# A change to a kernel

A Trainium2 kernel in raw Bass. Each change is traced through the code before it is run; then its result is given, and at the end why.

## The inputs

The reference program's inputs, by name, type and shape:

~~~text
x: float32 [4, 256, 256]
itok_BxS_13_99985: int32 [4, 256]
ctx_2048: float32 [4, 256, 256]
L0_attn_Wq: float32 [256, 256]
L0_attn_Wk: float32 [256, 256]
L0_attn_Wv: float32 [256, 256]
L0_attn_Wo: float32 [256, 256]
L0_attn_Wg1: float32 [256, 16]
L0_attn_Wg2: float32 [16, 256]
L0_attn_norm_weight: float32 [256]
L0_ffn_conv_w: float32 [256, 2]
L0_ffn_Wq: float32 [256, 128]
L0_ffn_Wk: float32 [256, 128]
L0_ffn_Wv: float32 [256, 256]
L0_ffn_Wg: float32 [256, 256]
L0_ffn_router_w: float32 [16, 16, 2]
L0_ffn_Wout: float32 [256, 256]
~~~

## The kernel

This version passes the check below. Parts that the changes do not touch are left out, as marked.

~~~python
from contextlib import ExitStack
import numpy as np
import concourse.bass as bass
from concourse import mybir
ALU = mybir.AluOpType
ACT = mybir.ActivationFunctionType
AX = mybir.AxisListType
F32 = mybir.dt.float32
I32 = mybir.dt.int32
P = 128
B, S, D = 4, 256, 256
TILES = B * S // P
KT = D // P
H, HD = 16, 16
HK = 8
L = B
E = 4
VOCAB = 12500
PER_EXPERT = VOCAB // E
LN_EPS, RMS_EPS = 1e-5, 1e-6
C_IDENT = 0
C_CAUSAL = C_IDENT + P
C_ROPE = C_CAUSAL + P
# ... lines 24 to 30 stand in the diff
C_END = C_SLOT + P
SLOTS = 7
ITEMS = [(0, 2), (2, 4), (4, 6), (6, 7)]
GROUPS = [(0, 0, 2), (0, 2, 4), (1, 0, 2), (1, 2, 3), (1, 3, 4)]
LATE = len(GROUPS) - 2
def shape_constants():
    c = np.zeros((P, C_END), np.float32)
    p = np.arange(P)
# ... lines 39 to 47 stand in the diff
        ang = (positions.astype(np.float32)[:, None] * theta[None, :]).astype(np.float64)
        cos, sin = np.cos(ang), np.sin(ang)
        return np.stack([np.concatenate([cos, cos], -1), np.concatenate([-sin, sin], -1)], 1)
    for half in range(2):
        c[:, C_ROPE + half * 2 * HD:C_ROPE + (half + 1) * 2 * HD] = rope(p + P * half, HD).reshape(P, -1)
# ... lines 53 to 61 left out
def decoder_block(nc, x, tokens, ctx, wq, wk, wv, wo, wg1, wg2, norm_w, conv_w, fwq, fwk, fwv, fwg, router, fwout,
                  consts, out):
    stack = ExitStack()
    with stack:
        def sb(name, shape, dt=F32):
            return stack.enter_context(nc.sbuf_tensor(name, shape, dt))
        bank = [stack.enter_context(nc.psum_tensor(f"bank{i}", [P, 512], F32)) for i in range(8)]
        made = {}
        def S_(name):
            if name not in made:
                made[name] = stack.enter_context(nc.semaphore(name))
            return made[name]
        con = sb("con", [P, C_END])
        x_sb = sb("x_sb", [P, TILES, D])
# ... lines 76 to 84 stand in the diff
        ctxT = sb("ctxT", [P, E, KT, D])
        slot_w = sb("slot_w", [P, SLOTS, KT, D])
# ... lines 87 to 97 left out
        before = sb("before", [P, 2, E - 1, SLOTS])
# ... lines 99 to 106 left out
        gate = sb("gate", [P, TILES, D])
        qk = sb("qk", [P, 2, 2 * D])
        rcos = sb("rcos", [P, 2, 2 * D])
        rsin = sb("rsin", [P, 2, 2 * D])
# ... lines 111 to 117 stand in the diff
        og = sb("og", [P, 4, D])
# ... lines 119 to 130 left out
        xs = sb("xs", [P, SLOTS, D])
        xsT = sb("xsT", [P, 2, KT, 2, P])
        zsil = rcos
        aT = rsin[:, :, :].rearrange("p b (s f n) -> p b s f n", s=2, f=KT)
        ys = qkr
        yg = sb("yg", [P, L, D])
# ... lines 137 to 143 stand in the diff
        ys_d = [nc.dram_tensor(f"ys_d{c}", (SLOTS * P, D), F32) for c in range(2)]
# ... lines 145 to 147 left out
        after = qx[:, :, :, :, :].rearrange("p b k h n -> p (b k h n)")
# ... lines 149 to 178 left out
        ident = con[:, C_IDENT:C_IDENT + P]
        causal = con[:, C_CAUSAL:C_CAUSAL + P]
        rope_c = con[:, C_ROPE:C_ROPE + 4 * HD].rearrange("p (f c d) -> p f c d", f=2, c=2)
        decay = con[:, C_DECAY:C_DECAY + 2 * H].rearrange("p (c h) -> p c h", c=2)
        rope2 = con[:, C_ROPE2:C_ROPE2 + L * 2 * HK].rearrange("p (l c d) -> p l c d", l=L, c=2)
# ... lines 184 to 189 stand in the diff
            return ap.rearrange("p (h e) -> p h e", e=e)
        def two(ap):
# ... lines 192 to 197 stand in the diff
            return 7 if j >= L and j % 2 else 2
# ... lines 199 to 206 left out
        def _(eng):
            eng.dma_start(con[:, :], consts).then_inc(S_("consts_in"), 16)
            for g in range(TILES // 2):
                if g == 1:
                    eng.dma_start(w_v[:, :, :], rows(wv)).then_inc(S_("wv_in"), 16)
# ... lines 212 to 214 left out
            eng.dma_start(w_o[:, :, :], rows(wo)).then_inc(S_("wo_in"), 16)
            eng.dma_start(ctx_sb[:, :, :, :], ctx.rearrange("e (k p) d -> p e k d", p=P)).then_inc(S_("ctx_in"), 16)
            eng.dma_start(f_w1[:, :, 0:128], rows(fwq)).then_inc(S_("f_in"), 16)
            eng.dma_start(f_w1[:, :, 384:512], rows(fwk)).then_inc(S_("f_in"), 16)
            eng.dma_start(f_w1[:, :, 128:384], rows(fwv)).then_inc(S_("f_in"), 16)
            eng.dma_start(f_w2[:, :, 0:D], rows(fwg)).then_inc(S_("f_in"), 16)
            eng.dma_start(f_out[:, :, :], rows(fwout)).then_inc(S_("f_in"), 16)
            eng.dma_start(cw[:, :, :], rows(conv_w)).then_inc(S_("f_in"), 16)
            eng.dma_start(rt[:, :, :, :].rearrange("p h e r -> p (h e r)"),
                          router.rearrange("h e r -> (h e r)").partition_broadcast(P)).then_inc(S_("f_in"), 16)
# ... lines 225 to 267 stand in the diff
                    for qk_ in range(2):
                        eng.tensor_tensor(
                            heads(rope_tab[:, half, cs, qk_ * D:(qk_ + 1) * D]),
                            rope_c[:, half, cs, :].unsqueeze(1).to_broadcast([P, H, HD]),
                            decay[:, qk_, :].unsqueeze(2).to_broadcast([P, H, HD]),
                            ALU.mult).then_inc(S_("rope_tab"), 1)
            def sine_part(i):
                eng.wait_ge(S_("rope_tab"), 4 * (i // L + 1))
                if i >= 2:
                    eng.wait_ge(S_("roped"), i - 1)
# ... lines 278 to 320 left out
            def ln_scale(n, i):
                ln_rstd(n, i)
                eng.wait_ge(S_(f"ln{n}_rstd"), 2 * i + 2)
                eng.tensor_scalar(shift[:, n, i:i + 1], agg[:, n, i, 0:1], rstd[:, n, i:i + 1], -1.0,
                                  ALU.mult, ALU.mult).then_inc(S_(f"ln{n}_shift"), 1)
# ... lines 326 to 490 left out
            root_of_last(3)
# ... lines 492 to 501 stand in the diff
               .then_inc(S_("tok_in"), 16)
            def silu_qk(i):
                eng.wait_ge(S_("qk_made"), i + 1)
                if i >= 2:
                    eng.wait_ge(S_("roped"), i - 1)
                eng.activation(qk[:, i % 2, :], bank[0][:, :], ACT.Silu).then_inc(S_("qk_silu"), 1)
            def copy_v(i):
# ... lines 509 to 511 left out
                if i >= 3:
                    eng.wait_ge(S_("o_made"), 4 * (i - 2))
                    eng.wait_ge(S_("state_made"), min(i - 2, L))
                eng.activation(v_sb[:, i % 3, :, 0:HD], heads(bank[1][:, 0:D]), ACT.Copy).then_inc(S_("v_copied"), 1)
            def expand_q(i):
                eng.wait_ge(S_("qkT_made"), i + 1)
                if i >= 2:
                    eng.wait_ge(S_("scores_made"), 4 * (i - 1))
                    eng.wait_ge(S_("o_made"), 4 * (i - 1))
# ... lines 521 to 531 stand in the diff
                    eng.wait_ge(S_("o_ms"), i - 1)
                eng.activation(osq[:, i % 2, :], og[:, i % 4, :], ACT.Square).then_inc(S_("o_squared"), 1)
            def scale1(i):
                eng.wait_ge(S_("ln0_shift"), i + 1)
                eng.activation(h1[:, i, :], x1[:, i % 2, :], ACT.Identity, bias=shift[:, 0, i:i + 1],
                               scale=rstd[:, 0, i:i + 1]).then_inc(S_("h1_done"), 1)
# ... lines 538 to 541 left out
            def copy_ctxT(n):
                eng.wait_ge(S_("ctxT_made"), n + 1)
                eng.activation(ctxT[:, n, :, :], bank[3 + n % 2][:, :].rearrange("p (k d) -> p k d", k=KT), ACT.Copy)\
                   .then_inc(S_("ctxT_copied"), 1)
            def copy_oT(i):
# ... lines 547 to 549 left out
                eng.activation(oT[:, i % 2, :], bank[5][:, :], ACT.Copy).then_inc(S_("oT_copied"), 1)
            def copy_onT(i):
                eng.wait_ge(S_("onT_made"), i + 1)
# ... lines 553 to 561 stand in the diff
                if i == 0:
                    for n in range(E):
                        copy_ctxT(n)
                if i + 1 < TILES:
# ... lines 566 to 576 left out
            def copy_xsT(n):
                s0, s1 = ITEMS[n % len(ITEMS)]
                eng.wait_ge(S_("xsT_made"), n + 1)
                if n >= 2:
                    eng.wait_ge(S_("z_made"), n - 1)
                eng.activation(xsT[:, n % 2, :, 0:s1 - s0, :],
                               bank[7][:, :].rearrange("p (k s n) -> p k s n", k=KT, s=2)[:, :, 0:s1 - s0, :], ACT.Copy)\
                   .then_inc(S_("xsT_copied"), 1)
            def silu_z(n):
                s0, s1 = ITEMS[n % len(ITEMS)]
# ... lines 587 to 592 stand in the diff
                s0, s1 = ITEMS[n % len(ITEMS)]
# ... lines 594 to 600 stand in the diff
                              ys[:, n % 2, 0:(s1 - s0) * D].rearrange("p (s d) -> p s d", d=D))\
                   .then_inc(S_(f"ys_stored{n % len(ITEMS)}"), 16)
# ... lines 603 to 612 left out
            def copy_step(j):
                l, c = j % L, j // L
                eng.wait_ge(S_("f2_made"), j + 1)
                eng.activation(fd[:, c, l, :], bank[5][:, D:D + H], ACT.Copy).then_inc(S_("d_copied"), 1)
# ... lines 617 to 625 left out
                eng.activation(fv[:, c, l, :], bank[6][:, P:3 * P], ACT.Copy).then_inc(S_("fv_copied"), 1)
# ... lines 627 to 649 left out
            def step_in(j):
                silu_conv(j)
                if j % L < L - 1:
# ... lines 653 to 673 stand in the diff
            copy_ctxT(0)
# ... lines 675 to 716 left out
            scale1(3)
            copy_oT(6)
# ... lines 719 to 742 stand in the diff
            silu_z(4)
            scale2(0)
            copy_xsT(5)
# ... lines 746 to 799 left out
            finish(6)
# ... lines 801 to 815 stand in the diff
                ins.then_inc(S_("dve_chain"), 1)
                eng.wait_ge(S_("dve_chain"), chain[0])
            def mark_experts():
# ... lines 819 to 826 left out
                eng.tensor_copy(onehot[:, :, :, E - 1], ge[:, :, :, E - 2]).then_inc(S_("onehot"), 1)
            def place_tokens():
# ... lines 829 to 848 left out
                eng.tensor_copy(slot_e[:, :, :], slot_f[:, :, :]).then_inc(S_("slots_known"), 1)
            def inverse_root(dst, src, n, scale, eps, done):
# ... lines 851 to 853 left out
                for step in range(3):
                    link(eng.scalar_tensor_tensor(out=a, in0=v, scalar=-0.5, in1=dst, op0=ALU.mult, op1=ALU.mult))
                    link(eng.tensor_tensor(a, a, dst, ALU.mult))
                    last = eng.scalar_tensor_tensor(out=dst, in0=a, scalar=1.5, in1=dst, op0=ALU.add, op1=ALU.mult)
                    if step < 2:
                        link(last)
                last.then_inc(S_(done), 1)
# ... lines 861 to 865 left out
            def rope_add(i):
                eng.wait_ge(S_("cosine"), i + 1)
                eng.wait_ge(S_("sine"), 2 * i + 2)
                if i >= 2:
                    eng.wait_ge(S_("qkT_made"), i - 1)
                    eng.wait_ge(S_("kT_made"), i - 1)
                    eng.wait_ge(S_("state_made"), min(i - 1, L))
                eng.tensor_tensor(qkr[:, i % 2, :], rcos[:, i % 2, :], rsin[:, i % 2, :], ALU.add)\
                   .then_inc(S_("roped"), 1)
            def mask_scores(i, g):
                eng.wait_ge(S_("scores_made"), 4 * i + g + 1)
                if i >= 2:
                    eng.wait_ge(S_("o_made"), 4 * (i - 1))
                eng.tensor_tensor(probs[:, i % 2, 4 * g:4 * g + 4, :],
                                  bank[3 + g % 2][:, :].rearrange("p (h n) -> p h n", h=4),
# ... lines 881 to 896 stand in the diff
                eng.wait_ge(S_("o_squared"), i + 1)
                if i >= 4 and i % 2 == 0:
                    eng.wait_ge(S_("o_rstd"), i // 2 - 1)
                eng.tensor_reduce(oms[:, i // 2 % 2, i % 2, :], heads(osq[:, i % 2, :]), AX.X, ALU.add)\
# ... lines 901 to 912 left out
            def residual1(i):
                eng.wait_ge(S_("wo_made"), i + 1)
                if i >= 2:
                    eng.wait_ge(S_("h1_done"), i - 1)
                eng.tensor_tensor(x1[:, i % 2, :], bank[6][:, D:2 * D], x_sb[:, i, :], ALU.add)\
                   .then_inc(S_("ln0_sum"), 1)
                ln_stats(0, i, x1[:, i % 2, :])
# ... lines 920 to 927 left out
            def centre_values(k):
                eng.wait_ge(S_("wd"), KT)
                link(eng.tensor_reduce(wv_sum[:, k, :], heads(f_w1[:, k, 128:384]), AX.X, ALU.add))
                eng.scalar_tensor_tensor(out=heads(f_w1[:, k, 128:384]),
                                         in0=wv_sum[:, k, :].unsqueeze(2).to_broadcast([P, H, HD]),
                                         scalar=-1.0 / HD, in1=heads(f_w1[:, k, 128:384]),
                                         op0=ALU.mult, op1=ALU.add).then_inc(S_("wv_centred"), 1)
# ... lines 935 to 958 left out
            def activate(n):
                s0, s1 = ITEMS[n % len(ITEMS)]
# ... lines 961 to 1002 left out
            def pair_weights(g):
# ... lines 1004 to 1013 left out
                eng.tensor_tensor(wg, sm, coef[:, 0:n * H].rearrange("p (l h) -> p l h", l=n).unsqueeze(2)
                                  .to_broadcast([P, n, l1, H]), ALU.mult).then_inc(S_("weights"), 1)
            def weigh_pairs(g):
# ... lines 1017 to 1021 left out
                for l in range(l0, l1):
                    a, b = pair(l), pair(l + 1)
                    eng.tensor_tensor(amat[:, a * H:b * H].rearrange("p (m h) -> p m h", h=H),
                                      dots[:, a * H:b * H].rearrange("p (m h) -> p m h", h=H),
                                      wg[:, l - l0, 0:l + 1, :], ALU.mult).then_inc(S_("amat"), 1)
# ... lines 1027 to 1069 left out
            def residual3(g):
                c, l0, l1 = GROUPS[g]
                eng.wait_ge(S_("fout_made"), L * c + l1)
                for l in range(l0, l1):
                    j = L * c + l
                    if j >= 4:
                        eng.wait_ge(S_("out_done"), j - 3)
                    eng.tensor_tensor(x3[:, j % 4, :], bank[4][:, (l - l0) * D:(l - l0 + 1) * D], h2[:, j, :],
# ... lines 1078 to 1087 stand in the diff
            copy_xT(4)
            copy_xT(5)
# ... lines 1090 to 1168 left out
            residual1(4)
            gate_o(7)
# ... lines 1171 to 1181 stand in the diff
            activate(4)
# ... lines 1183 to 1239 left out
        def _(eng):
            def transpose2(dst, src):
                for k in range(KT):
                    last = eng.transpose(dst[:, k * P:(k + 1) * P], src[:, k * P:(k + 1) * P], ident)
                return last
            def project(dst, lhsT, w):
# ... lines 1246 to 1257 stand in the diff
                eng.wait_ge(S_(f"x_in{t // 2}"), 16)
# ... lines 1259 to 1271 stand in the diff
                else:
                    eng.wait_ge(S_("qk_silu"), i)
                eng.wait_ge(S_("xT_copied"), max(i, 1) + 1)
                project(bank[0][:, :], xT[:, :, i * P:(i + 1) * P], w_qk[:, :, :]).then_inc(S_("qk_made"), 1)
            def proj_v(i):
# ... lines 1277 to 1280 left out
                if i >= 3:
# ... lines 1282 to 1306 stand in the diff
            def scores(i, f):
                eng.wait_ge(S_("q_expanded"), 4 * i + 4)
                eng.wait_ge(S_("kT_copied"), i + 1)
                for half in range(2):
                    done = 4 * i + 2 * f + half
                    if done >= 2:
# ... lines 1313 to 1320 stand in the diff
                if g == 0:
# ... lines 1322 to 1338 stand in the diff
                                      probs[:, i % 2, h, :], start=(i < L), stop=True)
                last.then_inc(S_("o_made"), 1)
            def make_state(i):
# ... lines 1342 to 1349 stand in the diff
                eng.wait_ge(S_("oT_copied"), i + 1)
                eng.wait_ge(S_("v_copied"), min(i + 3, TILES))
                if i:
                    eng.wait_ge(S_("gated"), i)
                for g in range(4):
                    last = eng.transpose(bank[1][:, g * P:(g + 1) * P], oT[:, i % 2, g * P:(g + 1) * P], ident)
                last.then_inc(S_("o_back"), 1)
# ... lines 1357 to 1364 stand in the diff
                    for r in range(KT):
                        last = eng.transpose(bank[3 + n % 2][:, k * D + r * P:k * D + (r + 1) * P],
                                             ctx_sb[:, n, r, k * P:(k + 1) * P], ident)
                last.then_inc(S_("ctxT_made"), 1)
            def rank_tokens():
# ... lines 1370 to 1373 left out
                eng.wait_ge(S_("xT_copied"), TILES)
# ... lines 1375 to 1377 left out
                for b in range(B):
                    last = eng.matmul(bank[6][:, n:n + m], ones[:, :], flat[:, b * m:(b + 1) * m],
                                      start=(b == 0), stop=(b == B - 1))
                last.then_inc(S_("ranked"), 1)
# ... lines 1382 to 1404 left out
            def transpose_on(i):
                eng.wait_ge(S_("o_normed"), i + 1)
                if i:
                    eng.wait_ge(S_("ln0_sum"), i)
                else:
                    eng.wait_ge(S_("pos"), 1)
                transpose2(bank[6], on[:, i % 2, :]).then_inc(S_("onT_made"), 1)
            def project_o(i):
                if i == 0:
                    eng.wait_ge(S_("wo_scaled"), 2)
                eng.wait_ge(S_("onT_copied"), i + 1)
                project(bank[6][:, D:2 * D], onT[:, i % 2, :, :], w_o[:, :, :]).then_inc(S_("wo_made"), 1)
            def turn_slots(n):
                c, m = n // len(ITEMS), n % len(ITEMS)
                s0, s1 = ITEMS[m]
                eng.wait_ge(S_(f"xs_in{m}"), 16 * (c + 1))
                if n:
                    eng.wait_ge(S_("xsT_copied"), n)
                else:
                    eng.wait_ge(S_("kT_copied"), TILES)
                for q in range(s0, s1):
                    for k in range(KT):
                        a = (2 * k + q - s0) * P
                        last = eng.transpose(bank[7][:, a:a + P], xs[:, q, k * P:(k + 1) * P], ident)
                last.then_inc(S_("xsT_made"), 1)
            def slots_up(n):
# ... lines 1431 to 1438 stand in the diff
                    eng.wait_ge(S_(f"slot_w{q}"), 16 * (c + 1))
                    for f in range(KT):
                        a = (2 * (q - s0) + f) * P
                        for k in range(KT):
                            last = eng.matmul(bank[0][:, a:a + P], slot_w[:, q, k, f * P:(f + 1) * P],
                                              xsT[:, n % 2, k, q - s0, :], start=(k == 0), stop=(k == KT - 1))
                last.then_inc(S_("z_made"), 1)
            def slots_down(n):
# ... lines 1447 to 1459 stand in the diff
                eng.wait_ge(S_("h2_done"), j + 1)
                if j == 0:
                    eng.wait_ge(S_("q_expanded"), 4 * TILES)
                elif j <= L:
# ... lines 1464 to 1466 left out
                else:
                    eng.wait_ge(S_("conv"), 2 * (j - 1))
                    eng.wait_ge(S_("prev"), prev_of(j - 1))
                    if j == L + 1:
                        eng.wait_ge(S_("xsT_copied"), 2 * len(ITEMS))
                transpose2(bank[h2_bank(j)], h2[:, j, :]).then_inc(S_("h2T_made"), 1)
            def project_step(j):
# ... lines 1474 to 1477 left out
                else:
                    eng.wait_ge(S_("turned"), 4 * KT * 3)
                    eng.wait_ge(S_("wd"), 2)
                    eng.wait_ge(S_("oT_copied"), TILES)
                n = D + H + (P if l < 3 else 0)
                project(bank[5][:, 0:n], uT[:, j % 2, :, :], f_w2[:, :, 0:n]).then_inc(S_("f2_made"), 1)
                if j:
                    eng.wait_ge(S_("fv_copied"), j)
                else:
                    eng.wait_ge(S_("wv_centred"), 2)
                    eng.wait_ge(S_("ln0_sum"), TILES)
                project(bank[6][:, :], uT[:, j % 2, :, :], f_w1[:, :, :]).then_inc(S_("f1_made"), 1)
                if l < 2:
# ... lines 1491 to 1493 left out
                    elif j == L:
                        eng.wait_ge(S_("activated"), 2 * len(ITEMS))
# ... lines 1496 to 1499 left out
            def transpose_f(g):
# ... lines 1501 to 1504 left out
                else:
                    eng.wait_ge(S_("gated"), TILES)
# ... lines 1507 to 1509 left out
            def project_out(g):
# ... lines 1511 to 1513 left out
                    eng.wait_ge(S_("ln2_sum"), L * c + l0)
# ... lines 1515 to 1550 stand in the diff
            turn_q(2)
# ... lines 1552 to 1638 left out
            attend(7, 2)
# ... lines 1640 to 1661 stand in the diff
            slots_up(4)
            turn_slots(5)
            transpose_h2(0)
            slots_down(4)
# ... lines 1666 to 1701 left out
def kernel(**inputs):
# ... lines 1703 to 1708 left out
    for name in _INS:
        a = _np.ascontiguousarray(inputs[name])
        arrays[f"in_{name}"] = a
        args.append(nc.dram_tensor(f"in_{name}", a.shape, _mybir.dt.from_np(a.dtype), kind="ExternalInput").ap())
    c = shape_constants()
    arrays["shape_constants"] = c
    args.append(nc.dram_tensor("shape_constants", c.shape, _mybir.dt.float32, kind="ExternalInput").ap())
    args.append(nc.dram_tensor("out", (B, S, D), _mybir.dt.float32, kind="ExternalOutput").ap())
# ... lines 1717 to 1719 left out
~~~

## The check

Each version is built for the chip and then run in the instruction-level simulator with its race detector on. The run must end, and the outputs must be finite and agree with the reference within bounds. A version can fail by a data race, a semaphore race, a deadlock, NaN or inf, wrong values, a read of memory that it has not written, or a refusal by the build. The simulator fills memory that was never written with NaN and refuses most reads of bytes that still belong to an earlier tile.

## Change 1, to the kernel above

~~~diff
--- before.py
+++ after.py
@@ -24,7 +24,7 @@
 C_DECAY = C_ROPE + 2 * 2 * HD
 C_HEAD = C_DECAY + 2 * H
 C_CHUNK = C_HEAD + 4
-C_ROPE2 = C_CHUNK + 2 * KT
+C_ROPE2 = C_CHUNK + H
 C_TRIL = C_ROPE2 + L * 2 * HK
 C_POW = C_TRIL + L * L * H
 C_SLOT = C_POW + 1
@@ -39,9 +39,8 @@
     c[:, C_IDENT:C_IDENT + P] = np.eye(P)
     c[:, C_CAUSAL:C_CAUSAL + P] = p[None, :] >= p[:, None]
     slope = 2.0 ** (-8.0 * (np.arange(H) + 1.0) / H)
-    for f in range(KT):
-        for half in range(2):
-            c[:, C_CHUNK + 2 * f + half] = np.exp(-slope * P)[f * (H // KT) + p // HD] * (p // 64 == half)
+    for h in range(H):
+        c[:, C_CHUNK + h] = np.exp(-slope * P)[h] * (p // HD == h % (H // KT))
     def rope(positions, dim):
         half = dim // 2
         theta = (np.float32(10000.0) ** (-2.0 * np.arange(half, dtype=np.float32) / np.float32(dim))).astype(np.float32)
@@ -76,9 +75,9 @@
         xT = sb("xT", [P, KT, B * S])
         w_qk = sb("w_qk", [P, KT, 2 * D])
         w_v = sb("w_v", [P, KT, D])
-        w_g1 = sb("w_g1", [P, KT, HD])
-        w_g2 = sb("w_g2", [HD, D])
-        w_g = sb("w_g", [P, KT, D])
+        w_g1 = sb("w_g1", [P, KT, 32])
+        w_g2 = sb("w_g2", [64, D])
+        xg = sb("xg", [64, 2, 2, P])
         w_o = sb("w_o", [P, KT, D])
         nw = sb("nw", [P, KT])
         ctx_sb = sb("ctx_sb", [P, E, KT, D])
@@ -111,7 +110,8 @@
         qkr = sb("qkr", [P, 2, 2 * D])
         v_sb = sb("v_sb", [P, 3, H, 32])
         qx = sb("qx", [P, 2, KT, 4, P])
-        kT = sb("kT", [P, 2, KT, P])
+        qp = sb("qp", [P, 2, KT, P])
+        kT = sb("kT", [P, 3, KT, P])
         probs = sb("probs", [P, 2, H, P])
         state = sb("state", [P, B, KT, D])
         oT = sb("oT", [P, 2, 512])
@@ -137,7 +137,6 @@
         spare = yg[:, :, :].rearrange("p l n -> p (l n)")
         rt = spare[:, 0:512].rearrange("p (h e r) -> p h e r", h=H, r=2)
         wk_sin = spare[:, 512:768].rearrange("p (k n) -> p k n", k=KT)
-        w_g1T = spare[0:HD, 768:1024]
         rdiff = sb("rdiff", [P, D])
         wv_sum = sb("wv_sum", [P, KT, H])
         xs_d = [nc.dram_tensor(f"xs_d{c}", (SLOTS * P, D), F32) for c in range(2)]
@@ -184,6 +183,7 @@
         tril = con[:, C_TRIL:C_TRIL + L * L * H].rearrange("p (l m h) -> p l m h", l=L, m=L)
         half_neg = con[:, C_POW:C_POW + 1]
         count = con[:, C_SLOT:C_SLOT + P]
+        chunk = con[:, C_CHUNK:C_CHUNK + H]
         def rows(w):
             return w.rearrange("(k p) n -> p k n", p=P)
         def heads(ap, e=HD):
@@ -192,6 +192,8 @@
             return ap.rearrange("p (k n) -> p k n", k=KT)
         def x_bank(t):
             return t if t < 2 else 6 + t % 2
+        def y_bank(n):
+            return 3 if n >= len(ITEMS) else 0
         def pool_pairs(l):
             return (l + 1) // 2
         def h2_bank(j):
@@ -225,43 +227,62 @@
             eng.wait_ge(S_("zeros"), 2)
             for c in range(2):
                 eng.dma_start(xs_d[c][:, :].rearrange("(s q) d -> q s d", q=P), xs[:, :, :]).then_inc(S_("xs_zeroed"), 16)
+            chosen = []
             def expert_of(c, s):
                 return eng.value_load(slot_e[0:1, c, s:s + 1], min_val=0, max_val=E - 1)
             def fetch_expert(s, e):
                 eng.dma_start(slot_w[:, s, :, :], ctxT[:, bass.ds(e, 1), :, :].rearrange("p o k n -> p (o k) n"))\
                    .then_inc(S_(f"slot_w{s}"), 16)
-            def load_slots(c, m):
-                s0, s1 = ITEMS[m]
-                eng.wait_ge(S_(f"scattered{c}"), 16 * L)
-                if c:
-                    eng.wait_ge(S_("xsT_made"), m + 1)
-                eng.dma_start(xs[:, s0:s1, :], xs_d[c][s0 * P:s1 * P, :].rearrange("(s q) d -> q s d", q=P))\
-                   .then_inc(S_(f"xs_in{m}"), 16)
-            eng.wait_ge(S_("slots_known"), 1)
-            eng.wait_ge(S_("ctxT_copied"), E)
-            for s in range(SLOTS):
+            def fetch_first(s):
+                if s == 0:
+                    eng.wait_ge(S_("slots_known"), 1)
+                    eng.wait_ge(S_("ctxT_copied"), E)
                 fetch_expert(s, expert_of(0, s))
-            for m in range(len(ITEMS)):
-                load_slots(0, m)
-            chosen = [expert_of(1, s) for s in range(SLOTS)]
-            for m in range(len(ITEMS)):
-                if m == len(ITEMS) - 1:
-                    for k in range(len(ITEMS)):
-                        load_slots(1, k)
+            def choose_second():
+                eng.wait_ge(S_("slots_known"), 1)
+                for s in range(SLOTS):
+                    chosen.append(expert_of(1, s))
+            def fetch_second(m):
                 eng.wait_ge(S_("y_made"), m + 1)
                 for s in range(*ITEMS[m]):
                     fetch_expert(s, chosen[s])
-            for j in range(TILES):
+            def load_first(m):
+                s0, s1 = ITEMS[m]
+                eng.wait_ge(S_("scattered0"), 16 * L)
+                eng.dma_start(xs[:, s0:s1, :], xs_d[0][s0 * P:s1 * P, :].rearrange("(s q) d -> q s d", q=P))\
+                   .then_inc(S_(f"xs_in{m}"), 16)
+            def load_second(m):
+                s0, s1 = ITEMS[m]
+                eng.wait_ge(S_("scattered1"), 16 * L)
+                eng.wait_ge(S_("xsT_made"), m + 1)
+                eng.dma_start(xs[:, s0:s1, :], xs_d[1][s0 * P:s1 * P, :].rearrange("(s q) d -> q s d", q=P))\
+                   .then_inc(S_(f"xs_in{m}"), 16)
+            def store_out(j):
                 c, b = j // L, j % L
                 eng.wait_ge(S_("out_done"), j + 1)
                 eng.dma_start(out[b, c * P:(c + 1) * P, :], y[:, j, :]).then_inc(S_("stored"), 16)
+            for s in range(SLOTS):
+                fetch_first(s)
+            for m in range(len(ITEMS)):
+                load_first(m)
+            choose_second()
+            for m in range(len(ITEMS) - 1):
+                fetch_second(m)
+            for m in range(len(ITEMS)):
+                load_second(m)
+            fetch_second(len(ITEMS) - 1)
+            for j in range(TILES):
+                store_out(j)
             eng.wait_ge(S_("stored"), 16 * TILES)
         @block.gpsimd
         def _(eng):
             def clear():
+                eng.memset(w_g1[:, :, :], 0.0).then_inc(S_("wg_zeros"), 1)
+                eng.memset(w_g2[:, :], 0.0).then_inc(S_("wg_zeros"), 1)
                 eng.memset(v_sb[:, :, :, :], 0.0).then_inc(S_("zeros"), 1)
                 eng.memset(xs[:, :, :], 0.0).then_inc(S_("zeros"), 1)
                 eng.memset(ones[:, :], 1.0).then_inc(S_("ones"), 1)
+                eng.memset(state[:, :, :, :], 0.0).then_inc(S_("state_zeros"), 1)
             def rope_table(half):
                 eng.wait_ge(S_("consts_in"), 16)
                 for cs in range(2):
@@ -492,10 +513,12 @@
             root_of_last(4)
         @block.scalar
         def _(eng):
-            eng.dma_start(w_g1[:, :, :], rows(wg1)).then_inc(S_("wg1_in"), 16)
-            eng.dma_start(w_g2[:, :], wg2).then_inc(S_("wg2_in"), 16)
             eng.dma_start(w_qk[:, :, 0:D], rows(wq)).then_inc(S_("wqk_in"), 16)
             eng.dma_start(w_qk[:, :, D:2 * D], rows(wk)).then_inc(S_("wqk_in"), 16)
+            eng.wait_ge(S_("wg_zeros"), 2)
+            eng.dma_start(w_g1[:, :, 0:HD], rows(wg1), allow_slow_non_contiguous=True).then_inc(S_("wg1_in"), 16)
+            for half in range(2):
+                eng.dma_start(w_g2[32 * half:32 * half + HD, :], wg2).then_inc(S_("wg2_in"), 16)
             eng.dma_start(nw[:, :], norm_w.rearrange("(k p) -> p k", p=P), allow_slow_non_contiguous=True)\
                .then_inc(S_("wo_in"), 16)
             eng.dma_start(tok_c[:, :, :], tokens.rearrange("b (c p) -> p b c", p=P), allow_slow_non_contiguous=True)\
@@ -521,11 +544,13 @@
                 for n in range(4):
                     eng.activation(qx[:, i % 2, :, n, :], two(bank[2][:, 0:2 * P]), ACT.Copy,
                                    scale=con[:, C_HEAD + n:C_HEAD + n + 1]).then_inc(S_("q_expanded"), 1)
+                if i >= L:
+                    eng.activation(qp[:, i % 2, :, :], two(bank[2][:, 0:2 * P]), ACT.Copy).then_inc(S_("q_plain"), 1)
             def copy_kT(i):
                 eng.wait_ge(S_("kT_made"), i + 1)
-                if i >= 2:
-                    eng.wait_ge(S_("scores_made"), 4 * (i - 1))
-                eng.activation(kT[:, i % 2, :, :], two(bank[7][:, 0:D]), ACT.Copy).then_inc(S_("kT_copied"), 1)
+                if i >= 3:
+                    eng.wait_ge(S_("scores_made"), 4 * (i - 2))
+                eng.activation(kT[:, i % 3, :, :], two(bank[7][:, 0:D]), ACT.Copy).then_inc(S_("kT_copied"), 1)
             def square_o(i):
                 eng.wait_ge(S_("gated"), i + 1)
                 if i >= 2:
@@ -553,9 +578,15 @@
                 if i >= 2:
                     eng.wait_ge(S_("wo_made"), i - 1)
                 eng.activation(onT[:, i % 2, :, :], two(bank[6][:, 0:D]), ACT.Copy).then_inc(S_("onT_copied"), 1)
-            def sigmoid_gate(t):
-                eng.wait_ge(S_("gate_made"), t + 1)
-                eng.activation(gate[:, t, :], bank[4 + t % 2][:, 0:D], ACT.Sigmoid).then_inc(S_("gate_sig"), 1)
+            def copy_low(c):
+                eng.wait_ge(S_("low_made"), c + 1)
+                eng.activation(xg[:, c, :, :], two(bank[3][0:64, c * D:(c + 1) * D]), ACT.Copy)\
+                   .then_inc(S_("low_copied"), 1)
+            def sigmoid_gate(c):
+                eng.wait_ge(S_("gate_made"), c + 1)
+                for half in range(2):
+                    eng.activation(gate[:, L * c:L * c + L, :].rearrange("p (m a) n -> p a m n", a=2)[:, half, :, :],
+                                   two(bank[4 + half][:, :]), ACT.Sigmoid).then_inc(S_("gate_sig"), 1)
             def attention_round(i):
                 expand_q(i)
                 copy_kT(i)
@@ -587,6 +618,8 @@
                 eng.wait_ge(S_("z_made"), n + 1)
                 if n >= 2:
                     eng.wait_ge(S_("activated"), n - 1)
+                else:
+                    eng.wait_ge(S_("roped"), TILES)
                 eng.activation(zsil[:, n % 2, 0:(s1 - s0) * D], bank[0][:, 0:(s1 - s0) * D], ACT.Silu)\
                    .then_inc(S_("z_silu"), 1)
             def copy_ys(n):
@@ -594,7 +627,11 @@
                 eng.wait_ge(S_("y_made"), n + 1)
                 if n >= 2:
                     eng.wait_ge(S_(f"ys_stored{(n - 2) % len(ITEMS)}"), 16 * ((n - 2) // len(ITEMS) + 1))
-                eng.activation(ys[:, n % 2, 0:(s1 - s0) * D], bank[3][:, 0:(s1 - s0) * D], ACT.Copy)\
+                if n == 0:
+                    eng.wait_ge(S_("qkT_made"), TILES)
+                    eng.wait_ge(S_("kT_made"), TILES)
+                    eng.wait_ge(S_("state_made"), L)
+                eng.activation(ys[:, n % 2, 0:(s1 - s0) * D], bank[y_bank(n)][:, 0:(s1 - s0) * D], ACT.Copy)\
                    .then_inc(S_("ys_copied"), 1)
                 eng.wait_ge(S_("ys_copied"), n + 1)
                 eng.dma_start(ys_d[n // len(ITEMS)][s0 * P:s1 * P, :].rearrange("(s q) d -> q s d", q=P),
@@ -653,21 +690,17 @@
                     keep_prev(j)
             copy_v(0)
             silu_qk(0)
-            sigmoid_gate(0)
             silu_qk(1)
-            sigmoid_gate(1)
-            sigmoid_gate(2)
             copy_kT(0)
             silu_qk(2)
-            sigmoid_gate(3)
             expand_q(0)
+            copy_low(0)
+            sigmoid_gate(0)
+            copy_low(1)
+            sigmoid_gate(1)
             silu_qk(3)
             copy_v(1)
-            sigmoid_gate(4)
-            sigmoid_gate(5)
             expand_q(1)
-            sigmoid_gate(6)
-            sigmoid_gate(7)
             copy_kT(1)
             silu_qk(4)
             copy_v(2)
@@ -719,24 +752,24 @@
             square_o(6)
             copy_onT(4)
             copy_oT(7)
-            copy_xsT(0)
             square_o(7)
             copy_onT(5)
             scale1(4)
-            copy_xsT(1)
-            silu_z(0)
-            copy_xsT(2)
             copy_onT(6)
             scale1(5)
-            copy_xsT(3)
-            silu_z(1)
-            copy_ys(0)
             copy_onT(7)
             scale1(6)
+            scale1(7)
+            copy_xsT(0)
+            silu_z(0)
+            copy_ys(0)
+            copy_xsT(1)
+            silu_z(1)
+            copy_ys(1)
+            copy_xsT(2)
             silu_z(2)
-            copy_ys(1)
             copy_ys(2)
-            scale1(7)
+            copy_xsT(3)
             silu_z(3)
             copy_ys(3)
             copy_xsT(4)
@@ -801,15 +834,9 @@
             finish(7)
         @block.vector
         def _(eng):
-            def copy_wg1T():
-                eng.wait_ge(S_("wg1T_made"), 1)
-                eng.tensor_copy(w_g1T[:, :], bank[2][0:HD, 0:D]).then_inc(S_("wg1T_copied"), 1)
             def copy_xT(t):
                 eng.wait_ge(S_("xT_made"), t + 1)
                 eng.tensor_copy(xT[:, :, t * P:(t + 1) * P], two(bank[x_bank(t)][:, 0:2 * P])).then_inc(S_("xT_copied"), 1)
-            def copy_wg():
-                eng.wait_ge(S_("wg_made"), 1)
-                eng.tensor_copy(w_g[:, :, :].rearrange("p k n -> p (k n)"), bank[3][:, :]).then_inc(S_("wg_copied"), 1)
             chain = [0]
             def link(ins):
                 chain[0] += 1
@@ -881,16 +908,16 @@
                                   causal.unsqueeze(1).to_broadcast([P, 4, P]), ALU.mult).then_inc(S_("probs"), 1)
             def decay_state(b):
                 eng.wait_ge(S_("state_made"), b + 1)
-                for f in range(KT):
-                    for half in range(2):
-                        n, a = 2 * f + half, half * P
-                        eng.tensor_scalar(state[:, b, f, a:a + P], bank[7][:, n * P:(n + 1) * P],
-                                          con[:, C_CHUNK + n:C_CHUNK + n + 1], None, ALU.mult).then_inc(S_("state"), 1)
+                eng.wait_ge(S_("state_zeros"), 1)
+                eng.tensor_tensor(heads(state[:, b, :, :].rearrange("p f n -> p (f n)"), 32)[:, :, 0:HD],
+                                  heads(bank[7][:, 0:D]), chunk.unsqueeze(2).to_broadcast([P, H, HD]), ALU.mult)\
+                   .then_inc(S_("state"), 1)
             def gate_o(i):
                 eng.wait_ge(S_("o_back"), i + 1)
                 if i >= 4:
                     eng.wait_ge(S_("o_normed"), i - 3)
                     eng.wait_ge(S_("o_squared"), i - 3)
+                eng.wait_ge(S_("gate_sig"), 2 * (i // L) + 2)
                 eng.tensor_tensor(heads(og[:, i % 4, :]), heads(bank[1][:, :], 32)[:, :, 0:HD],
                                   heads(gate[:, i, :]), ALU.mult).then_inc(S_("gated"), 1)
             def sum_o(i):
@@ -1078,10 +1105,8 @@
                                       ALU.add).then_inc(S_("ln2_sum"), 1)
                 for l in range(l0, l1):
                     ln_stats(2, L * c + l, x3[:, l, :])
-            copy_wg1T()
             copy_xT(0)
             copy_xT(1)
-            copy_wg()
             copy_xT(2)
             copy_xT(3)
             mark_experts()
@@ -1171,11 +1196,11 @@
             sum_o(7)
             root_o(3)
             residual1(5)
+            residual1(6)
+            residual1(7)
             activate(0)
-            residual1(6)
             activate(1)
             activate(2)
-            residual1(7)
             activate(3)
             residual2(0)
             residual2(1)
@@ -1246,12 +1271,6 @@
                 for k in range(KT):
                     last = eng.matmul(dst, lhsT[:, k, :], w[:, k, :], start=(k == 0), stop=(k == KT - 1))
                 return last
-            def turn_wg1():
-                eng.wait_ge(S_("consts_in"), 16)
-                eng.wait_ge(S_("wg1_in"), 16)
-                for k in range(KT):
-                    last = eng.transpose(bank[2][0:HD, k * P:(k + 1) * P], w_g1[:, k, :], ident)
-                last.then_inc(S_("wg1T_made"), 1)
             def transpose_x(t):
                 if t == 0:
                     eng.wait_ge(S_("consts_in"), 16)
@@ -1259,13 +1278,6 @@
                 if t >= 4:
                     eng.wait_ge(S_("xT_copied"), t - 1)
                 transpose2(bank[x_bank(t)], x_sb[:, t, :]).then_inc(S_("xT_made"), 1)
-            def make_wg():
-                eng.wait_ge(S_("wg2_in"), 16)
-                eng.wait_ge(S_("wg1T_copied"), 1)
-                for k in range(KT):
-                    last = eng.matmul(bank[3][:, k * D:(k + 1) * D], w_g1T[:, k * P:(k + 1) * P], w_g2[:, :],
-                                      start=True, stop=True)
-                last.then_inc(S_("wg_made"), 1)
             def proj_qk(i):
                 if i == 0:
                     eng.wait_ge(S_("wqk_in"), 32)
@@ -1282,25 +1294,39 @@
                     eng.wait_ge(S_("gated"), i - 2)
                 eng.wait_ge(S_("xT_copied"), max(i, 1) + 1)
                 project(bank[1][:, 0:D], xT[:, :, i * P:(i + 1) * P], w_v[:, :, :]).then_inc(S_("v_made"), 1)
-            def proj_gate(t):
-                if t == 0:
-                    eng.wait_ge(S_("wg_copied"), 1)
-                eng.wait_ge(S_("xT_copied"), t + 1)
-                if t >= 2:
-                    eng.wait_ge(S_("gate_sig"), t - 1)
-                project(bank[4 + t % 2][:, 0:D], xT[:, :, t * P:(t + 1) * P], w_g[:, :, :]).then_inc(S_("gate_made"), 1)
+            def gate_low(c):
+                eng.wait_ge(S_("wg1_in"), 16)
+                eng.wait_ge(S_("xT_copied"), L * (c + 1))
+                if c:
+                    eng.wait_ge(S_("low_copied"), 1)
+                for b in range(L):
+                    t = L * c + b
+                    for k in range(KT):
+                        last = eng.matmul(bank[3][32 * (b % 2):32 * (b % 2) + 32, c * D + b // 2 * P:c * D + (b // 2 + 1) * P],
+                                          w_g1[:, k, :], xT[:, k, t * P:(t + 1) * P],
+                                          start=(k == 0), stop=(k == KT - 1))
+                last.then_inc(S_("low_made"), 1)
+            def proj_gate(c):
+                eng.wait_ge(S_("wg2_in"), 32)
+                eng.wait_ge(S_("low_copied"), c + 1)
+                if c:
+                    eng.wait_ge(S_("gate_sig"), 2)
+                for m in range(2):
+                    for half in range(2):
+                        rows_ = slice(32 * half, 32 * half + 32)
+                        last = eng.matmul(bank[4 + half][:, m * D:(m + 1) * D], xg[rows_, c, m, :], w_g2[rows_, :],
+                                          start=True, stop=True)
+                last.then_inc(S_("gate_made"), 1)
             def turn_q(i):
                 eng.wait_ge(S_("roped"), i + 1)
                 if i:
                     eng.wait_ge(S_("q_expanded"), 4 * i)
-                else:
-                    eng.wait_ge(S_("wg1T_copied"), 1)
                 transpose2(bank[2], qkr[:, i % 2, 0:D]).then_inc(S_("qkT_made"), 1)
             def turn_k(i):
                 eng.wait_ge(S_("roped"), i + 1)
                 if i:
                     eng.wait_ge(S_("kT_copied"), i)
-                    eng.wait_ge(S_("state"), 2 * KT * min(i, L))
+                    eng.wait_ge(S_("state"), min(i, L))
                 else:
                     eng.wait_ge(S_("xT_copied"), TILES)
                 transpose2(bank[7], qkr[:, i % 2, D:2 * D]).then_inc(S_("kT_made"), 1)
@@ -1313,8 +1339,9 @@
                         eng.wait_ge(S_("probs"), done - 1)
                     else:
                         eng.wait_ge(S_("ctxT_copied"), 4)
+                        eng.wait_ge(S_("gate_sig"), 4)
                     rows_ = slice(64 * half, 64 * half + 64)
-                    eng.matmul(bank[3 + half][:, :], kT[rows_, i % 2, f, :],
+                    eng.matmul(bank[3 + half][:, :], kT[rows_, i % 3, f, :],
                                qx[rows_, i % 2, f, :, :].rearrange("p h n -> p (h n)"),
                                start=True, stop=True).then_inc(S_("scores_made"), 1)
             def attend(i, g):
@@ -1322,17 +1349,15 @@
                     if i:
                         eng.wait_ge(S_("oT_copied"), i)
                     else:
-                        eng.wait_ge(S_("gate_sig"), TILES)
+                        eng.wait_ge(S_("gate_sig"), 4)
                     eng.wait_ge(S_("v_copied"), i + 1)
                     if i >= L:
-                        eng.wait_ge(S_("state"), 2 * KT * (i - L + 1))
+                        eng.wait_ge(S_("state"), i - L + 1)
+                        eng.wait_ge(S_("q_plain"), i - L + 1)
                 eng.wait_ge(S_("probs"), 4 * i + g + 1)
                 if i >= L:
-                    for n in range(4):
-                        h = 4 * g + n
-                        eng.matmul(bank[5][32 * n:32 * n + 32, g * P:(g + 1) * P],
-                                   state[:, i - L, h // 8, 32 * (h % 8):32 * (h % 8) + 32],
-                                   qx[:, i % 2, h // 8, n, :], start=True, stop=False)
+                    eng.matmul(bank[5][:, g * P:(g + 1) * P], state[:, i - L, g // 2, P * (g % 2):P * (g % 2) + P],
+                               qp[:, i % 2, g // 2, :], start=True, stop=False)
                 for n in range(4):
                     h = 4 * g + n
                     last = eng.matmul(bank[5][32 * n:32 * n + 32, g * P:(g + 1) * P], v_sb[:, i % 3, h, :],
@@ -1342,8 +1367,8 @@
                 eng.wait_ge(S_("kT_copied"), i + 1)
                 eng.wait_ge(S_("v_copied"), i + 1)
                 for f in range(KT):
-                    last = eng.matmul(bank[7][:, f * D:(f + 1) * D], qkr[:, i % 2, D + f * P:D + (f + 1) * P],
-                                      v_sb[:, i % 3, 8 * f:8 * f + 8, :].rearrange("p h e -> p (h e)"),
+                    last = eng.matmul(bank[7][:, f * P:(f + 1) * P], qkr[:, i % 2, D + f * P:D + (f + 1) * P],
+                                      v_sb[:, i % 3, 8 * f:8 * f + 8, 0:HD],
                                       start=True, stop=True)
                 last.then_inc(S_("state_made"), 1)
             def turn_back(i):
@@ -1357,8 +1382,8 @@
             def turn_expert(n):
                 if n == 0:
                     eng.wait_ge(S_("ctx_in"), 16)
-                    eng.wait_ge(S_("gate_sig"), TILES)
-                    eng.wait_ge(S_("wg_copied"), 1)
+                    eng.wait_ge(S_("gate_sig"), 4)
+                    eng.wait_ge(S_("low_copied"), 2)
                 if n >= 2:
                     eng.wait_ge(S_("ctxT_copied"), n - 1)
                 for k in range(KT):
@@ -1431,8 +1456,10 @@
                 c, m = n // len(ITEMS), n % len(ITEMS)
                 s0, s1 = ITEMS[m]
                 eng.wait_ge(S_("xsT_copied"), n + 1)
-                if n:
+                if n > len(ITEMS):
                     eng.wait_ge(S_("activated"), n)
+                elif n:
+                    eng.wait_ge(S_("ys_copied"), n)
                 else:
                     eng.wait_ge(S_("qk_silu"), TILES)
                 for q in range(s0, s1):
@@ -1447,13 +1474,13 @@
                 m = n % len(ITEMS)
                 s0, s1 = ITEMS[m]
                 eng.wait_ge(S_("activated"), n + 1)
-                if n:
+                if n > len(ITEMS):
                     eng.wait_ge(S_("ys_copied"), n)
-                else:
+                elif n == len(ITEMS):
                     eng.wait_ge(S_("probs"), 4 * TILES)
                 for q in range(s0, s1):
                     for f in range(KT):
-                        last = eng.matmul(bank[3][:, (q - s0) * D:(q - s0 + 1) * D], aT[:, n % 2, q - s0, f, :],
+                        last = eng.matmul(bank[y_bank(n)][:, (q - s0) * D:(q - s0 + 1) * D], aT[:, n % 2, q - s0, f, :],
                                           slot_w[:, q, f, :], start=(f == 0), stop=(f == KT - 1))
                 last.then_inc(S_("y_made"), 1)
             def transpose_h2(j):
@@ -1515,36 +1542,30 @@
                 for l in range(l0, l1):
                     project(bank[4][:, (l - l0) * D:(l - l0 + 1) * D], fT[:, l - l0, :, :], f_out[:, :, :])\
                         .then_inc(S_("fout_made"), 1)
-            turn_wg1()
             transpose_x(0)
             transpose_x(1)
-            make_wg()
             proj_v(0)
             transpose_x(2)
             transpose_x(3)
             proj_qk(0)
             transpose_x(4)
             transpose_x(5)
-            proj_gate(0)
             proj_qk(1)
             transpose_x(6)
             transpose_x(7)
-            proj_gate(1)
-            proj_gate(2)
             turn_k(0)
             proj_qk(2)
-            proj_gate(3)
             turn_q(0)
             make_state(0)
             rank_tokens()
+            gate_low(0)
+            proj_gate(0)
+            gate_low(1)
+            proj_gate(1)
             proj_qk(3)
             turn_q(1)
             proj_v(1)
-            proj_gate(4)
-            proj_gate(5)
             proj_qk(4)
-            proj_gate(6)
-            proj_gate(7)
             turn_k(1)
             proj_v(2)
             turn_expert(0)
@@ -1640,22 +1661,22 @@
             attend(7, 3)
             project_o(4)
             turn_back(7)
+            transpose_on(5)
+            project_o(5)
+            transpose_on(6)
+            project_o(6)
+            transpose_on(7)
+            project_o(7)
             turn_slots(0)
-            transpose_on(5)
+            slots_up(0)
+            slots_down(0)
             turn_slots(1)
-            slots_up(0)
-            project_o(5)
+            slots_up(1)
+            slots_down(1)
             turn_slots(2)
+            slots_up(2)
+            slots_down(2)
             turn_slots(3)
-            transpose_on(6)
-            slots_up(1)
-            project_o(6)
-            slots_down(0)
-            transpose_on(7)
-            slots_up(2)
-            slots_down(1)
-            project_o(7)
-            slots_down(2)
             slots_up(3)
             slots_down(3)
             turn_slots(4)
~~~

### Trace

1. Hunks in order.
- Constants: C_CHUNK grows from 4 to 16 columns, and the chunk mask is now per head.
- Buffers: w_g1 is [P,2,32], w_g2 is [64,D], xg and qp are new, kT has three slots, and w_g and w_g1T go.
- Helpers: `chunk` and `y_bank`.
- Sync queue: rewritten as small functions.
- GpSimd: memsets of w_g1, w_g2 and state.
- ScalarE: padded gate loads behind `wg_zeros`, a `q_plain` copy out of bank 2, kT modulo 3, `copy_low`, a paired `sigmoid_gate`, new waits in `silu_z` and `copy_ys`, and a new order.
- VectorE: one-op `decay_state`, a `gate_sig` wait in `gate_o`, and the residual1 calls moved before activate.
- TensorE: `gate_low` on bank 3, `proj_gate` on banks 4 and 5, state on bank 7 columns 0:256, one state matmul per g on bank 5, slots_down in bank 0 for n<4, and a new order.

2. Is the padded gate path complete? ScalarE waits `wg_zeros` 2, then loads w_g1 columns 0:16 and w_g2 rows 0:16 and 32:48. The remaining columns and rows are zero. `gate_low` waits `wg1_in` 16 and `proj_gate` waits `wg2_in` 32, which matches two DMAs. Every byte that is read has been written.

3. Does the index mapping hold? For b=3, gate_low writes bank 3 partitions 32:64, columns c*256+128 onward. `copy_low` puts this in xg[32:64, c, 1]. proj_gate with m=1, half=1 writes bank 5 columns 256:512. The sigmoid stores at m=1, a=1, so t=4c+3. Row tiles 0 and 32 go to different banks, so the row-tile rule is kept.

4. Gate semaphores: sigmoid_gate gives 2 per c, 4 in all. proj_gate(1) waits 2, turn_expert(0) waits 4 and `low_copied` 2, and attend(0,0) waits 4. gate_low(1) waits `low_copied` 1 before touching bank 3. gate_o waits 2 for i<4, then 4. The queue orders on TensorE and ScalarE agree: low 0, gate 0, low 1, gate 1.

5. State values: make_state f=1 writes bank 7 columns 128:256 for heads 8 to 15. decay_state multiplies by chunk[p,h], nonzero where p//16 == h%8, and stores 16 of each 32 columns. The other columns come from the memset, and `state_zeros` is awaited. attend g=3 reads f=1 columns 128:256, that is heads 12 to 15. Rows of foreign heads are zero, so an unmasked qp suffices if C_HEAD is a 0/1 mask. The line that fills C_HEAD is left out.

6. Bank 5 accumulation: the state matmul with start=True covers four quadrants and columns g*P onward. The four value matmuls with start=False add where those bits are set. The Trainium skill's PSUM page gives `first_mm` a clear of the whole bank in the written quadrants. Earlier g columns are already finished, so their data stays.

7. make_state passes the rhs as [P,8,16] against a 2-D output of 128 columns. The element counts agree. The Trainium skill does not say that the ranks must match.

8. kT slots: copy_kT(3) waits `scores_made` 4, which is scores(0) complete. copy_kT(7) waits 20, through scores(4), the last reader of slot 1. Both are enough. turn_k waits `state` min(i, L), matching one increment per b.

9. qp overwrite: expand_q(6) waits `o_made` 20, so attend(4) has finished with slot 0. attend(4,0) waits `q_plain` 1 and attend(7,0) waits 4. The write-to-read side is covered.

10. Who protects bank 2 while qp is copied? expand_q(i) issues four copies with `q_expanded`, then for i>=4 a fifth, `eng.activation(qp[...], two(bank[2][:, 0:2 * P]), ACT.Copy).then_inc(S_("q_plain"), 1)`. The next writer is turn_q(i+1), which waits `roped` and `q_expanded` 4*(i+1). For i=4, turn_q(5) waits 20, met by the fourth copy. The fifth may still be reading bank 2 when TensorE writes its transposes there. The function's own waits do not order the pair.

11. Could an earlier TensorE instruction close it? attend(4,0) waits `q_plain` 1. scores(4,0) waits `kT_copied` 5, and a copy_kT(4) queued after expand_q(4) would cover it too. Either must be issued before turn_q(5). The deciding order is left out. In the printed part turn_q(1) and turn_q(2) both come before any scores call. turn_q(i) and scores(i-1) also need the same `q_expanded` count, 4*i. If that lead persists, turn_q(5), turn_q(6) and turn_q(7) are exposed.

12. Does `roped` carry the order? On ScalarE silu_qk(2) precedes expand_q(0), and silu_qk(3) precedes expand_q(1). rope_add(i+1) thus depends on a silu issued before expand_q(i). rope_add's printed waits name no later ScalarE copy, so those waits alone give no cover. transpose_h2(0) on bank 2 comes after attend(7,0), so that later use is safe.

13. Slots in bank 0: slots_up(1) waits `ys_copied` 1, slots_up(4) waits 4, and slots_up(5) waits `activated` 5. slots_down(0) waits `activated` 1, and slots_down(4) uses bank 3 after `probs` 32. slots_down(5) waits `ys_copied` 5. No overlap is left.

14. Is there a cycle in the new order? TensorE finishes project_o(7) before turn_slots(0). VectorE runs residual1(5) to (7) before activate(0), and ScalarE runs scale1(7) before copy_xsT(0). transpose_on(7) waits `ln0_sum` 7, from residual1(6), which needs scale1(4). After that each item goes up, silu, activate, down, copy. On Sync, fetch_second(2) needs `y_made` 3 and load_second(3) needs `xsT_made` 4, both before slots_down(3). The chain advances.

15. Aliases: silu_z(0) waits `roped` 8 before writing rcos. copy_ys(0) waits `qkT_made` 8, `kT_made` 8 and `state_made` 4 before writing qkr. Both are closed.

16. Weighing: the gate, state and slot rewrites hold on the printed lines. The one open access is the qp read of bank 2 against turn_q, whose wait still counts only the four older copies. Only an unseen issue order could cover it, and the printed start of the order points the other way. A data race on bank 2 is the likeliest failure, with a pass nearly as plausible.

Verdict before the run: it fails with a data race (chance of passing: 46 in 100).

### Result

The version passed the check.

## Why change 1 passed

A near version deadlocked:

~~~text
DeadlockException: Deadlock detected!
simulate(): machine quiescent with 9 timeline(s) still parked — deadlock:
  Core 0: PE waits for ACT, ACT waits for PE.
  Core 0: PE is stuck at I-2822 (EventSemaphore, just before kernel.py:1470): ys_copied (Sem207) is 0 and must be >= 1. ACT I-1041 (Activation, kernel.py:634) would add 1, but comes 5 instructions after I-1033, where ACT is stuck; 7 more instructions would add to it.
  Core 0: ACT is stuck at I-1033 (Activation, kernel.py:613): z_made (Sem205) is 1 and must be >= 2. PE I-2831 (Matmult, kernel.py:1470) would add 1, but comes 8 instructions after I-2822, where PE is stuck; 6 more instructions would add to it.
[cut]
~~~

From that version to this one:

~~~diff
--- before.py
+++ after.py
@@ -753,22 +753,22 @@
             copy_onT(4)
             copy_oT(7)
-            copy_xsT(0)
             square_o(7)
             copy_onT(5)
             scale1(4)
-            copy_xsT(1)
-            silu_z(0)
-            copy_xsT(2)
             copy_onT(6)
             scale1(5)
-            copy_xsT(3)
-            silu_z(1)
-            copy_ys(0)
             copy_onT(7)
             scale1(6)
+            scale1(7)
+            copy_xsT(0)
+            silu_z(0)
+            copy_ys(0)
+            copy_xsT(1)
+            silu_z(1)
+            copy_ys(1)
+            copy_xsT(2)
             silu_z(2)
-            copy_ys(1)
             copy_ys(2)
-            scale1(7)
+            copy_xsT(3)
             silu_z(3)
             copy_ys(3)
@@ -1197,9 +1197,9 @@
             root_o(3)
             residual1(5)
+            residual1(6)
+            residual1(7)
             activate(0)
-            residual1(6)
             activate(1)
             activate(2)
-            residual1(7)
             activate(3)
             residual2(0)
@@ -1662,20 +1662,20 @@
             project_o(4)
             turn_back(7)
+            transpose_on(5)
+            project_o(5)
+            transpose_on(6)
+            project_o(6)
+            transpose_on(7)
+            project_o(7)
             turn_slots(0)
-            transpose_on(5)
+            slots_up(0)
+            slots_down(0)
             turn_slots(1)
-            slots_up(0)
-            project_o(5)
+            slots_up(1)
+            slots_down(1)
             turn_slots(2)
+            slots_up(2)
+            slots_down(2)
             turn_slots(3)
-            transpose_on(6)
-            slots_up(1)
-            project_o(6)
-            slots_down(0)
-            transpose_on(7)
-            slots_up(2)
-            slots_down(1)
-            project_o(7)
-            slots_down(2)
             slots_up(3)
             slots_down(3)
~~~

The tightest place is bank 0, which for the first four items holds both the `slots_up` result and the `slots_down` result. `slots_up(n)` therefore waits `ys_copied` n for n = 1 to 4.

The code's rule is that `copy_ys(n-1)` must be reachable before `slots_up(n)` completes. `copy_ys(0)` needs `y_made` 1 from `slots_down(0)`.

In the near version TensorE issued `slots_up(1)` before `slots_down(0)`, and ScalarE issued `copy_xsT(3)` and `silu_z(1)`, which both wait `z_made` 2, before `copy_ys(0)`. The message shows this cycle: PE waits for `ys_copied` 1, and ACT waits for `z_made` 2 in `copy_xsT(3)`, the first of the two, with the adding copy behind it.

Now TensorE runs `slots_up(0)`, `slots_down(0)`, `turn_slots(1)`, `slots_up(1)`. ScalarE runs `silu_z(0)`, `copy_ys(0)`, `copy_xsT(1)`, `silu_z(1)`, and `copy_xsT(3)` only after `copy_ys(2)`. Every item closes before the next one reuses bank 0.

The VectorE move is needed too. `transpose_on(7)` now precedes `slots_up(0)` and waits `ln0_sum` 7, from `residual1(6)`. With `activate(0)` still ahead of `residual1(6)`, another cycle would likely follow (not run).

On a chip. No chip run of this version is shown, and a pass in the simulator leaves that open.

The trace in hindsight. Steps 10 and 11 led to the wrong forecast. Step 10 correctly found that `turn_q(i+1)` waits for `roped` and `q_expanded` 4*(i+1), neither of which the fifth copy raises. Step 11 then assumed "If that lead persists, turn_q(5), turn_q(6) and turn_q(7) are exposed". It extrapolated from `turn_q(1)` and `turn_q(2)`, though no `q_plain` copy exists before i = 4. Its "Either must be issued before turn_q(5)" was also too narrow, because `turn_k(5)` waits `kT_copied` 5 as well.

The printed lines offered possible cover. `turn_k(i+1)` waits `kT_copied` i+1, and `attend(i, 0)` waits `q_plain`. Placed before `turn_q(i+1)`, the `q_plain` wait would order the pair, and the `kT_copied` wait would too where `copy_kT(i)` is queued after `expand_q(i)`. The order for i = 5 to 7 is not printed, so what protects it stays open. The simulator's pass shows only that no race was reported.

Step 14 reached the right result for the item chain, but never tested why `slots_down(0)` must precede `slots_up(1)`. The other counts, among them 4 and 20 in step 8 and 20 in step 9, recount correctly.

To carry over. When two pipeline stages are made to share one PSUM bank, check on every engine's queue that the copy which frees the bank, and all it depends on, comes before the next item's first use. A missing wait inside one function is a race only if no earlier wait on the same queue covers it.
